# A change to a kernel

A Trainium2 kernel in raw Bass. Each change is traced through the code before it is run; then its result is given, and at the end why.

## The inputs

From the reference program:

~~~python
kernel_name = 'mk_vit_tower_d4_tok_img768_r4_8829eb'
~~~

The reference program's inputs, by name, type and shape:

~~~text
x: float32 [16, 96, 96, 3]
L0_tok_W: float32 [768, 192]
L0_tok_class_emb: float32 [1, 1, 192]
L0_tok_pos_emb: float32 [1, 37, 192]
L0_attn_g_mamba: float32 [192]
L0_attn_w_in: float32 [192, 768]
L0_attn_conv_w: float32 [384, 4]
L0_attn_conv_b: float32 [384]
L0_attn_w_xproj: float32 [384, 33]
L0_attn_w_dt: float32 [1, 384]
L0_attn_b_dt: float32 [384]
L0_attn_A_log: float32 [384, 16]
L0_attn_D_skip: float32 [384]
L0_attn_w_out: float32 [384, 192]
L0_attn_g_moe: float32 [192]
L0_attn_w_router: float32 [192, 8]
L0_attn_g_exp: float32 [8, 192]
L0_attn_w1: float32 [8, 192, 768]
L0_attn_w3: float32 [8, 192, 768]
L0_attn_w2: float32 [8, 768, 192]
L0_ffn_gate_w: float32 [8, 192]
L0_ffn_gate_b: float32 [8]
L0_ffn_w_fc: float32 [8, 768, 192]
L0_ffn_b_fc: float32 [8, 768]
L0_ffn_w_proj: float32 [8, 192, 768]
L0_ffn_b_proj: float32 [8, 192]
L1_attn_theta: float32 [96]
L1_attn_W_combine: float32 [192, 96]
L1_ffn_ln_w: float32 [192]
L1_ffn_w_router: float32 [192, 16]
L1_ffn_wi: float32 [16, 192, 768]
L1_ffn_wo: float32 [16, 768, 192]
L2_attn_norm1_w: float32 [192]
L2_attn_norm2_w: float32 [192]
L2_attn_wq: float32 [192, 512]
L2_attn_wk: float32 [192, 512]
L2_attn_wv: float32 [192, 192]
L2_attn_wo: float32 [192, 192]
L2_attn_bo: float32 [192]
L2_attn_u_param: float32 [8, 64]
L2_attn_v_param: float32 [8, 64]
L2_attn_w_pos: float32 [8, 64, 32]
L2_attn_w1: float32 [192, 384]
L2_attn_b1: float32 [384]
L2_attn_w2: float32 [384, 192]
L2_attn_b2: float32 [192]
L2_ffn_w_fc: float32 [192, 6144]
L2_ffn_w_proj: float32 [6144, 192]
L2_ffn_w_gate: float32 [192, 8]
L3_attn_w_qkv: float32 [576, 192]
L3_attn_b_qkv: float32 [576]
L3_attn_w_out: float32 [192, 192]
L3_attn_b_out: float32 [192]
L3_ffn_gate_w: float32 [192, 16]
L3_ffn_gate_b: float32 [16]
L3_ffn_fc1_w: float32 [16, 192, 384]
L3_ffn_fc1_b: float32 [16, 384]
L3_ffn_ln_w: float32 [16, 384]
L3_ffn_ln_b: float32 [16, 384]
L3_ffn_fc2_w: float32 [16, 384, 192]
L3_ffn_fc2_b: float32 [16, 192]
~~~

## The kernel

This version passes the check below. Parts that the changes do not touch are left out, as marked.

~~~python
from contextlib import ExitStack
import numpy as np
import concourse.bass as bass
from concourse import mybir
F32 = mybir.dt.float32
BF16 = mybir.dt.bfloat16
ALU = mybir.AluOpType
ACT = mybir.ActivationFunctionType
AX = mybir.AxisListType
B, T, D = 16, 37, 192
N = B * T
P = 128
NT = (N + P - 1) // P
ROWS = [min(P, N - P * t) for t in range(NT)]
FULL = sum(r == P for r in ROWS)
LASTROWS = ROWS[-1]
NPAD = NT * P
HF = N // 2
KD = D // 2
PATCH = 768
KP = PATCH // P
DI, DS, DCONV = 384, 16, 4
NC_I = DI // P
FF = 768
NCH = FF // P
# ... lines 26 to 30 left out
PAIRS = B // 2
R2 = 64 + T
# ... lines 33 to 35 left out
CPB = 3
# ... lines 37 to 43 left out
QH = 12
LH, LDK, LDV = 8, 64, 24
NPOS = 32
NREL = 2 * T - 1
CONSTS = ["ident", "before", "steps128", "iota", "own_row", "tile_no", "shared_rows", "tok_onehot", "rev_iota", "head_mask12", "head_mask8", "khead12", "khead24", "rel_basis"]
def build(nc, io, out):
    with ExitStack() as ctx:
        def sb(name, shape, dtype=F32):
            return ctx.enter_context(nc.sbuf_tensor(name, shape, dtype))
        sems = {}
        def sem(name):
            if name not in sems:
                sems[name] = ctx.enter_context(nc.semaphore(name))
            return sems[name]
# ... lines 58 to 61 left out
        xT = sb("xT", [KD + 1, 2, N])
        xTg = sb("xTg", [KD, 2, 2, N])
        hT = sb("hT", [P, NCH, N])
# ... lines 65 to 67 left out
        ECOLS = sb("ECOLS", [P, BUFS, 6])
# ... lines 69 to 81 left out
        ident = sb("ident", [P, P])
# ... lines 83 to 113 left out
        before = sb("before", [P, P], BF16)
# ... lines 115 to 118 left out
        PH = ctx.enter_context(nc.psum_tensor("PH", [P, 4, 512], F32))
        PY = ctx.enter_context(nc.psum_tensor("PY", [P, 3, 512], F32))
        PG = ctx.enter_context(nc.psum_tensor("PG", [P, 512], F32))
        wide = [PH[:, 2 * c:2 * c + 2, :].rearrange("p a b -> p (a b)") for c in range(2)]
        def halves(buf, rows=P):
            return PH[0:rows, 2 * buf:2 * buf + 2, 0:HF]
        def two(ap):
            return ap.rearrange("p (h n) -> p h n", h=2)
        def ytile(t):
            return PY[0:ROWS[t], t // 2, (t % 2) * D:(t % 2) * D + D]
        def per_tile_groups(buf):
            full = buf[:, 0:FULL, :].rearrange("p (a b) d -> p a (b d)", b=2)
            return [(PY[:, 0:FULL // 2, 0:2 * D], full), (ytile(NT - 1), buf[0:LASTROWS, NT - 1, :])]
        loads = []
        late, early = [LATE], [24400]
        def place(name, shape, group):
            if group in (1, 2):
                return sb(name, shape)
            n = int(np.prod(shape[1:]))
            at = late if group == 3 else early
            v = arena[0:shape[0], at[0]:at[0] + n]
            at[0] += n
            if len(shape) == 3:
                v = v.rearrange("p (a b) -> p a b", b=shape[2])
            return v
        def resident(name, shape, src, dst=None, group=0):
            buf = place(name, shape, group)
            loads.append((dst(buf) if dst else buf[:], src, group))
# ... lines 147 to 152 stand in the diff
        loads.append((rev[:], io["rev_iota"], 0))
        before_f = arena[:, early[0]:early[0] + P]
        early[0] += P
        loads.append((before_f, io["before"], 0))
        loads.append((steps128[:], io["steps128"], 2))
        loads.append((iota[:], io["iota"], 2))
        loads.append((own_row[:], io["own_row"], 2))
        loads.append((tile_no[:], io["tile_no"], 2))
        loads.append((shared_rows[:], io["shared_rows"], 2))
# ... lines 162 to 164 left out
        w_in = resident("w_in_s", [KD, 2, 2 * DI], kt("w_in", KD, 2, 2 * DI), group=0)
        conv_w = resident("conv_w_s", [P, NC_I, DCONV], io["conv_w"], group=1)
        conv_b = resident("conv_b_s", [P, NC_I], io["conv_b"], group=1)
        w_xproj = resident("w_xproj_s", [P, NC_I, 2 * DS + 1], kt("w_xproj", P, NC_I, 33), group=1)
# ... lines 169 to 172 left out
        w_out0 = resident("w_out0_s", [P, NC_I, D], kt("w_out", P, NC_I, D), group=1)
        g_moe = resident("g_moe_s", [KD, 2], io["g_moe"], group=2)
        gate0 = resident("gate0_s", [KD, 2, 8], kt("router0", KD, 2, 8), group=2)
        gate1 = place("gate1_s", [KD + 1, 2, 8], 2)
        loads.append((gate1[0:KD], kt("gate1", KD, 2, 8), 2))
        loads.append((gate1[KD:KD + 1, 1, :], io["gate1_b"], 2))
        b_proj = resident("b_proj_s", [8, D], io["b_proj"], group=2)
        theta = resident("theta_s", [96, 1], io["theta"], group=2)
        w_comb = resident("w_comb_s", [96, D], io["w_comb"], group=2)
        mask12 = resident("mask12_s", [3 * T, 3], io["head_mask12"], group=2)
        mask8 = resident("mask8_s", [2 * T, 2], io["head_mask8"], group=2)
        khead12 = resident("khead12_s", [96, 12], io["khead12"], group=2)
        khead24 = resident("khead24_s", [96, 6], io["khead24"], group=2)
        ln_w1 = resident("ln_w1_s", [KD, 2], io["ln_w1"], group=2)
        gate2 = resident("gate2_s", [KD, 2, 16], kt("router2", KD, 2, 16), group=2)
        norm1_w = resident("norm1_w_s", [KD, 2], io["norm1_w"], group=2)
        norm2_w = resident("norm2_w_s", [KD, 2], io["norm2_w"], group=2)
# ... lines 190 to 197 stand in the diff
        basis = resident("basis_s", [NPOS, NREL], io["rel_basis"], group=2)
        fw1 = resident("fw1_s", [KD, 2, FH], kt("L2w1", KD, 2, FH), group=2)
        fb1 = resident("fb1_s", [P, NFH], io["L2b1"], group=2)
# ... lines 201 to 211 stand in the diff
        b_fc2 = resident("b_fc2_s", [16, D], io["fc2_b"], group=2)
        ones_row = ones[0:1, :]
        NLOAD = [16 * sum(g == k for _, _, g in loads) for k in range(4)]
        def view(at, shape, rows=P):
            n = int(np.prod(shape))
            v = arena[0:rows, at:at + n]
            if len(shape) == 2:
# ... lines 219 to 221 left out
            return v, at + n
# ... lines 223 to 227 left out
        XC = hT[:, 0:NC_I, :]
        SZ = hT[:, NC_I:2 * NC_I, :]
# ... lines 230 to 233 left out
        XS, a0 = view(0, [NC_I, B, T + 3])
# ... lines 235 to 244 left out
        QT, b_ = view(0, [4, NPAD])
        KB, b_ = view(b_, [2, B, 6 * T])
        KM, _ = view(4 * NPAD, [4, B, 2 * T])
        VB, b_ = view(b_, [B, D])
        PM, b_ = view(b_, [2, QH * T])
        PTS, b_ = view(b_, [2, 512])
        OSB, b_ = view(b_, [2, D])
        OT, b_ = view(b_, [2, N])
        amax, b_ = view(b_, [2, QH])
        asum, b_ = view(b_, [2, QH])
        arinv, b_ = view(b_, [2, QH])
        CX, b2 = view(b_, [3, N], rows=96)
        QV, b2 = view(b2, [3, N], rows=P)
# ... lines 258 to 260 left out
        assert c_ == 4 * NPAD + 2 * B * 6 * T
        WR, _ = view(c_, [4, 2 * NREL])
        RSB = hT.rearrange("p a n -> p (a n)")[:, 0:2 * LH * NREL].rearrange("p (a n) -> p a n", a=2)
        w_up, w_down, YK, PLACE, EQ_BLK, IN_BLK = [], [], [], [], [], []
        for j in range(5):
            width = [2 * FF, FF, FF, FF, FH][j]
            v_, d_ = view(0, [BUFS, 2, width], rows=KD + 1)
            w_up.append(v_)
            v_, d_ = view(d_, [BUFS, CHUNKS[j], D])
            w_down.append(v_)
            kt_ = PICKS[j] * NT
            PLACE.append(arena[:, d_:d_ + kt_ * P // 2].bitcast(BF16).rearrange("p (q n) -> p q n", n=P))
            v_, e_ = view(d_ + kt_ * P // 2, [kt_, NBLK[j]])
            EQ_BLK.append(v_)
            IN_BLK.append(arena[:, e_:e_ + kt_ * NBLK[j]].bitcast(BF16).rearrange("p (q a b) -> p q a b", a=2, b=NBLK[j]))
            assert e_ + kt_ * NBLK[j] <= d_ + COPIES[j] * NT * D
            v_, d_ = view(d_, [COPIES[j], NT, D])
            YK.append(v_)
            assert d_ <= LATE
        HID = hT.rearrange("p a n -> p (a n)")[:, 0:BUFS * NCH * P].rearrange("p (s m n) -> p s m n", s=BUFS, m=NCH)
# ... lines 281 to 285 left out
        bc_dram = nc.dram_tensor("bc_rows", (2 * DS, N), F32, kind="Internal").ap()
        rel_dram = nc.dram_tensor("rel_scratch", (NPAD, LH * NREL), F32, kind="Internal").ap()
# ... lines 288 to 301 left out
        def norm_v(v, n, src, dst, eps, centred):
            for t in range(NT):
                last = v.bn_stats(stats[:, t, :], src[:, t, :])
# ... lines 305 to 315 left out
            for t in range(NT):
                if centred:
                    last = v.tensor_scalar(dst[:, t, :], src[:, t, :], meanvar[:, t, 0:1], rstd[:, t:t + 1],
                                           ALU.subtract, ALU.mult)
                else:
                    last = v.tensor_scalar(dst[:, t, :], src[:, t, :], rstd[:, t:t + 1], None, ALU.mult)
# ... lines 322 to 325 left out
        def turn_pe(pe, m, n, src):
            for t in range(NT):
                pe.wait_ge(sem("normed"), NT * n + t + 1)
                for c in range(2):
                    last = pe.transpose(wide[c][0:KD, t * P:t * P + ROWS[t]], src[0:ROWS[t], t, c * KD:(c + 1) * KD],
                                        ident[0:ROWS[t], 0:ROWS[t]])
                    if t == NT - 1:
                        last.then_inc(sem("turned"), 1)
        def turn_v(v, m, g=None):
            v.wait_ge(sem("turned"), 2 * m + 1)
            if g is None:
                v.tensor_copy(xT[0:KD, 0, :], wide[0][0:KD, 0:N]).then_inc(sem("xT_v"), 1)
            else:
                v.tensor_scalar(xT[0:KD, 0, :], wide[0][0:KD, 0:N], g[:, 0:1], None, ALU.mult).then_inc(sem("xT_v"), 1)
        def turn_act(act, m, g=None):
            act.wait_ge(sem("turned"), 2 * m + 2)
            act.activation(xT[0:KD, 1, :], wide[1][0:KD, 0:N], ACT.Copy,
                           scale=1.0 if g is None else g[:, 1:2]).then_inc(sem("xT_a"), 1)
# ... lines 344 to 346 left out
        def tokens_pe(pe):
            def token_mm(t, lhsT, rhs, start, stop):
                return pe.matmul(PY[:, t // 2, (t % 2) * D:(t % 2) * D + D], lhsT, rhs, start=start, stop=stop,
                                 skip_group_check=True)
# ... lines 351 to 358 left out
        def tokens_v(v):
            v.wait_ge(sem("tokens_ready"), 1)
            v.tensor_copy(before[:], before_f)
            v.tensor_copy(X[:, 0:FULL, :].rearrange("p (a b) d -> p a (b d)", b=2), PY[:, 0:FULL // 2, 0:2 * D])
            link(v, v.tensor_copy(X[:, NT - 1, :], PY[:, 2, 0:D]))
        DTP = [halves(1), halves(0), PY[:, 0:2, 0:HF]]
# ... lines 365 to 376 left out
        def mamba_sp(sp):
# ... lines 378 to 380 left out
            for g in range(2):
                for first in (g * DS // 2, DS + g * DS // 2):
                    rows = bc_dram[first:first + DS // 2, :].unsqueeze(0).to_broadcast([P, DS // 2, N])
                    sp.dma_start(BC[:, first:first + DS // 2, :], rows).then_inc(sem(f"bc_in{g}"), 16)
        def mamba_pe(pe):
            turn_pe(pe, 0, 1, XR)
            xT_ready(pe, 0)
            for q in range(2 * NC_I):
# ... lines 389 to 392 left out
                for h in range(2):
                    for k in range(2):
                        last = pe.matmul(PH[:, 2 * (q % 2) + h, 0:HF], w_in[:, k, q * P:(q + 1) * P],
                                         xT[0:KD, k, h * HF:(h + 1) * HF], start=(k == 0), stop=(k == 1))
# ... lines 397 to 400 left out
            for h in range(2):
                for c in range(NC_I):
                    last = pe.matmul(PH[0:33, h, 0:HF], w_xproj[:, c, :], XC[:, c, h * HF:(h + 1) * HF],
# ... lines 404 to 406 left out
            for c in range(NC_I):
                for h in range(2):
                    o = [PH[:, 2 + h, 0:HF], PH[:, h, 0:HF], PY[:, h, 0:HF]][c]
                    last = pe.matmul(o, w_dt[32:33, c * P:(c + 1) * P], PAR[32:33, h * HF:(h + 1) * HF],
                                     start=True, stop=True)
                last.then_inc(sem("dt_ready"), 1)
            for c in range(NC_I):
# ... lines 414 to 417 left out
                o = [PH[:, 2 * (c % 2) + h, 0:HF] for h in range(2)]
                pe.wait_ge(sem("xd_ready"), c + 1)
                for h in range(2):
                    pe.matmul(o[h], ident[:, :], YT[:, c, h * HF:(h + 1) * HF], start=True, stop=False,
                              skip_group_check=True)
                with pe.Fori(0, DS // 2) as i:
                    for k in range(2):
                        pe.wait_ge(sem("hc_ready"), i * 2 + (c * DS + k + 1))
                        for h in range(2):
                            last = pe.matmul(o[h], ident[:, :], HC[:, k, h * HF:(h + 1) * HF], start=False, stop=True,
                                             skip_group_check=True)
                        last.then_inc(sem("y_summed"), 1)
            pe.wait_ge(sem("y_gated"), NC_I)
            for t in range(NT):
                for c in range(NC_I):
                    last = pe.matmul(ytile(t), YT[:, c, t * P:t * P + ROWS[t]], w_out0[:, c, :],
                                     start=(c == 0), stop=(c == NC_I - 1), skip_group_check=True)
            last.then_inc(sem("mamba_out"), 1)
        def mamba_v(v):
# ... lines 437 to 443 left out
            for c in range(NC_I):
                v.wait_ge(sem("xz_ready"), c + 1)
                v.tensor_copy(XS[:, c, :, 3:].rearrange("p (h b) t -> p h b t", h=2),
                              halves(c % 2).rearrange("p h (b t) -> p h b t", t=T)).then_inc(sem("xs_moved"), 1)
# ... lines 448 to 456 left out
            v.tensor_copy(two(PAR), halves(0, 33)).then_inc(sem("params_moved"), 1)
# ... lines 458 to 489 left out
            for c in range(NC_I):
# ... lines 491 to 497 left out
                v.tensor_tensor(two(YT[:, c, :]), halves(c % 2), two(SZ[:, c, :]), ALU.mult).then_inc(sem("y_gated"), 1)
# ... lines 499 to 503 left out
        def mamba_act(act):
# ... lines 505 to 507 left out
            for c in range(NC_I):
                act.wait_ge(sem("xz_ready"), NC_I + c + 1)
                act.activation(two(SZ[:, c, :]), halves((NC_I + c) % 2), ACT.Silu).then_inc(sem("z_moved"), 1)
            for c in range(NC_I):
                act.wait_ge(sem("conv_ready"), c + 1)
                act.activation(XC[:, c, :], XCP[:, c, :], ACT.Silu, bias=conv_b[:, c:c + 1]).then_inc(sem("xc_ready"), 1)
            for c in range(NC_I):
                act.wait_ge(sem("dt_ready"), c + 1)
                act.activation(two(SP_U[:, c, :]), DTP[c], ACT.Abs, bias=b_dt[:, c:c + 1]).then_inc(sem("dt_abs"), 1)
                act.activation(two(DT[:, c, :]), DTP[c], ACT.Relu, bias=b_dt[:, c:c + 1])
            for c in range(NC_I):
                act.wait_ge(sem("dt_abs"), c + 1)
                act.activation(SP_E[:, c, :], SP_U[:, c, :], ACT.Exp, scale=-1.0).then_inc(sem("sp_exp"), 1)
# ... lines 521 to 523 left out
            for c in range(NC_I):
                act.wait_ge(sem("sp_ln"), c + 1)
                act.activation(DTP[c], two(SP_L[:, c, :]), ACT.Exp, scale=-1.0).then_inc(sem("sp_inverse"), 1)
# ... lines 527 to 529 left out
            for c in range(NC_I):
                dt = DT[:, c, :].rearrange("p (b t) -> p b t", t=T)[:, :, 1:T]
                def coefficient(s, k):
                    if not first_states(c, s):
                        act.wait_ge(sem("scanned"), s + (c * DS - 1))
                    act.activation(AB[:, k, :].rearrange("p (b t) -> p b t", t=T)[:, :, 1:T], dt, ACT.Exp,
                                   scale=AN[:, c, bass.ds(s, 1)]).then_inc(sem("ab_ready"), 1)
# ... lines 537 to 553 left out
        def gate_pe(pe, j, E, w, src, bias):
            for t in range(NT):
                for k in range(2):
                    kk = KD + 1 if bias and k == 1 else KD
                    last = pe.matmul(PG[0:ROWS[t], t * 16:t * 16 + E], src[0:kk, k, t * P:t * P + ROWS[t]],
                                     w[0:kk, k, :], start=(k == 0), stop=(k == 1), skip_group_check=True)
# ... lines 560 to 566 left out
        def gate_v(v, j, E, kind):
            pg = PG[:, 0:16 * NT].rearrange("p (t e) -> p t e", e=16)
            sc, wk_, eq = SC[:, :, 0:E], W1_[:, :, 0:E], EQ[:, :, 0:E]
            def over(ap):
                return ap.unsqueeze(2).to_broadcast([P, NT, E])
# ... lines 572 to 578 left out
            else:
                link(v, v.tensor_reduce(MX[:, 3, :], sc, AX.X, ALU.max))
                v.tensor_tensor(wk_, sc, over(MX[:, 3, :]), ALU.subtract).then_inc(sem("gate_shifted"), 1)
# ... lines 582 to 584 left out
                link(v, v.tensor_tensor(wk_, wk_, over(TOPV[:, 1, :]), ALU.mult))
# ... lines 586 to 588 left out
            for r in range(picks):
                oh = OH[:, r, :, 0:E]
                link(v, v.tensor_reduce(MX[:, r, :], wk_, AX.X, ALU.max))
                link(v, v.tensor_tensor(eq, wk_, over(MX[:, r, :]), ALU.is_equal))
                link(v, v.tensor_tensor(eq, eq, rev[:, 0:E].unsqueeze(1).to_broadcast([P, NT, E]), ALU.mult))
                link(v, v.tensor_reduce(MX[:, 3, :], eq, AX.X, ALU.max))
                link(v, v.tensor_tensor(oh, eq, over(MX[:, 3, :]), ALU.is_equal))
# ... lines 596 to 616 left out
            last = v.tensor_tensor(comb, OH[:, 0, :, 0:E], over(weight[0]), ALU.mult)
            for r in range(1, picks):
                link(v, last)
                link(v, v.tensor_tensor(eq, OH[:, r, :, 0:E], over(weight[r]), ALU.mult))
# ... lines 621 to 625 left out
        def outbias_pe(pe, n, j, E, bias):
            pe.wait_ge(sem("comb_ready"), n + 1)
            for t in range(NT):
                last = pe.transpose(wide[1][0:E, t * P:t * P + ROWS[t]], COMB[0:ROWS[t], t, 0:E],
                                    ident[0:ROWS[t], 0:ROWS[t]])
            last.then_inc(sem("comb_turned"), 1)
            pe.wait_ge(sem("combT_ready"), n + 1)
            for t in range(NT):
                last = pe.matmul(ytile(t), CT[0:E, t * P:t * P + ROWS[t]], bias[0:E, :], start=True, stop=True,
                                 skip_group_check=True)
# ... lines 636 to 656 left out
        def count_pe(pe, j, E):
# ... lines 658 to 660 left out
            pe.matmul(pg[:, 0:FULL, 0:E], before[:], m[:, 0:FULL, 0:E], start=True, stop=False, skip_group_check=True)
            pe.matmul(pg[:, FULL, 0:E], before[0:LASTROWS, :], m[0:LASTROWS, FULL, 0:E], start=False, stop=False,
                      skip_group_check=True)
            for d in range(1, NT):
                pe.matmul(pg[:, d:NT, 0:E], ones_b[:], m[:, 0:NT - d, 0:E], start=False, stop=False, skip_group_check=True)
            for t in range(NT):
                last = pe.matmul(pg[:, NT, 0:E], ones_b[0:ROWS[t], :], m[0:ROWS[t], t, 0:E], start=False,
# ... lines 668 to 731 left out
        def experts_sp(sp, j, n, src, ups):
# ... lines 733 to 737 left out
            def load_cols(e, s, done):
                rows, n = io[f"m{j}_cols"].shape[1:]
# ... lines 740 to 766 left out
            for r in range(COPIES[j]):
                sp.dma_start(XD[r * NPAD:(r + 1) * NPAD, :].rearrange("(t p) d -> p t d", p=P), src[:])\
# ... lines 769 to 826 left out
        def combine_v(v, j):
            for r in range(PICKS[j]):
                v.wait_ge(sem(f"y_back{r}"), 16 * sum(c > r for c in COPIES[0:j + 1]))
                for t in range(NT):
                    x = X[0:ROWS[t], t, :]
                    last = v.scalar_tensor_tensor(x, YK[j][0:ROWS[t], r, t, :], PW[0:ROWS[t], r, t:t + 1], x,
# ... lines 833 to 837 left out
        def turned_block(b):
            return (PG if b % 2 == 0 else PY[:, 2, :])[0:KD, 0:2 * P]
        def turn_block_pe(pe, j, b, s):
# ... lines 841 to 843 left out
            for c in range(2):
                last = pe.transpose(turned_block(s)[:, c * P:(c + 1) * P], XIN[:, s, c * KD:(c + 1) * KD], ident[:, :])
            last.then_inc(sem("rows_turned"), 1)
        def block_input(eng, j, b, s, gain):
            eng.wait_ge(sem("rows_turned"), (b + 1) + FIRST[j])
            src = turned_block(s)
            if gain is None:
                last = eng.tensor_copy(XGT[0:KD, s, :, :].rearrange("p c n -> p (c n)"), src)
            else:
                for c in range(2):
                    last = eng.tensor_scalar(XGT[0:KD, s, c, :], src[:, c * P:(c + 1) * P], gain[:, c:c + 1], None, ALU.mult)
            last.then_inc(sem("input_ready"), 1)
        def up_bank(pe, j, bank, s, at):
            for q in range(CPB):
                for c in range(2):
                    last = pe.matmul(PH[:, bank, q * P:(q + 1) * P], w_up[j][0:KD, s, c, at + q * P:at + (q + 1) * P],
                                     XGT[0:KD, s, c, :], start=(c == 0), stop=(c == 1), skip_group_check=True)
            return last
        def down_block(pe, j, b, s, ready):
# ... lines 863 to 866 left out
            for m in range(CHUNKS[j]):
                last = pe.matmul(PY[:, s % 2, 0:D], HID[:, s, m, :], w_down[j][:, s, m, :], start=(m == 0),
                                 stop=(m == CHUNKS[j] - 1))
            last.then_inc(sem("down_ready"), 1)
        def out_block(v, j, b, s):
# ... lines 872 to 874 left out
            v.tensor_copy(out_rows[:, s, :], PY[:, s % 2, 0:D])\
# ... lines 876 to 899 left out
        def experts_act(act, j, func, bias=False):
            def step(b, s):
                if bias:
                    arrived(act, "down_in", DOWN_DMAS, j, b, s)
                for h in range(2):
                    act.wait_ge(sem(f"m{j}_up"), b * 2 + (h + 1))
                    src = PH[:, 2 * (s % 2) + h, 0:CPB * P]
                    if bias:
                        for q in range(CPB):
                            m = h * CPB + q
                            last = act.activation(HID[:, s, m, :], src[:, q * P:(q + 1) * P], func,
                                                  bias=ECOLS[:, s, m:m + 1])
                    else:
                        last = act.activation(HID[:, s, h * CPB:(h + 1) * CPB, :].rearrange("p m n -> p (m n)"), src, func)
# ... lines 914 to 960 left out
        def moe0_act(act):
# ... lines 962 to 964 left out
            def step(b, s):
                for h in range(2):
# ... lines 967 to 969 left out
                    act.activation(SIL[:, h, 0:CPB * P], PH[:, 2 * h, 0:CPB * P], ACT.Silu).then_inc(sem("m0_silu"), 1)
# ... lines 971 to 973 left out
        def moe0_v(v):
# ... lines 975 to 978 left out
            for c in range(2):
                last = v.tensor_scalar(xTg[:, 1, c, :], xT[0:KD, c, :], g_moe[:, c:c + 1], None, ALU.mult)
# ... lines 981 to 991 left out
            def products(b, s):
                for h in range(2):
                    v.wait_ge(sem("m0_upb"), b * 2 + (h + 1))
                    v.wait_ge(sem("m0_silu"), b * 2 + (h + 1))
                    v.tensor_tensor(HID[:, s, h * CPB:(h + 1) * CPB, :].rearrange("p m n -> p (m n)"),
                                    PH[:, 2 * h + 1, 0:CPB * P], SIL[:, h, 0:CPB * P], ALU.mult).then_inc(sem("m0_hid"), 1)
# ... lines 998 to 1012 left out
        def moe1_pe(pe):
            turn_pe(pe, 2, 3, XN)
            xT_ready(pe, 2)
            gate_pe(pe, 1, 8, gate1, xT, True)
# ... lines 1017 to 1020 left out
        def moe1_act(act):
            turn_act(act, 2)
            gate_act(act, 1, SOFT_PAIR)
            experts_act(act, 1, ACT.Gelu_apprx_tanh, bias=True)
# ... lines 1025 to 1032 left out
        def moe2_pe(pe):
            turn_pe(pe, 4, 6, XR)
            xT_ready(pe, 4)
            gate_pe(pe, 2, 16, gate2, xT, False)
# ... lines 1037 to 1053 left out
        def moe3_pe(pe):
            turn_pe(pe, 7, 10, XN)
            xT_ready(pe, 7)
            gate_pe(pe, 3, 8, gate3, xT, False)
# ... lines 1058 to 1071 left out
        def m4_up(pe, b, s):
# ... lines 1073 to 1076 left out
            for c in range(2):
                kk = KD + c
                last = pe.matmul(PH[:, s % 2, 0:FH], XGT[0:kk, s, c, :], w_up[4][0:kk, s, c, :],
                                 start=(c == 0), stop=(c == 1))
            last.then_inc(sem("m4_up"), 1)
        def m4_turn(pe, b, s):
# ... lines 1083 to 1085 left out
            for m in range(NFH):
                last = pe.transpose(PH[:, 2 + s % 2, m * P:(m + 1) * P], HG[:, s, m * P:(m + 1) * P], ident[:, :])
# ... lines 1088 to 1108 left out
        def m4_hidden(v, b, s):
            arrived(v, "down_in", DOWN_DMAS, 4, b, s)
            v.wait_ge(sem("m4_turned"), b + 1)
            for m in range(NFH):
                last = v.tensor_scalar(HID[:, s, m, :], PH[:, 2 + s % 2, m * P:(m + 1) * P], ECOLS[:, s, m:m + 1],
                                       ECOLS[:, s, NFH + m:NFH + m + 1], ALU.mult, ALU.add)
            last.then_inc(sem("m4_hid"), 1)
        def moe4_pe(pe):
            turn_pe(pe, 9, 12, XN)
            xT_ready(pe, 9)
            gate_pe(pe, 4, 16, gate4, xT, True)
# ... lines 1120 to 1140 left out
        def moe4_act(act):
# ... lines 1142 to 1144 left out
            def input_(b, s):
                act.wait_ge(sem("rows_turned"), (b + 1) + FIRST[4])
                act.activation(XGT[0:KD, s, :, :].rearrange("p c n -> p (c n)"), turned_block(s), ACT.Copy)\
                    .then_inc(sem("input_ready"), 1)
            def gelu(b, s):
                act.wait_ge(sem("m4_up"), b + 1)
                act.activation(HG[:, s, :], PH[:, s % 2, 0:FH], ACT.Gelu).then_inc(sem("m4_gelu"), 1)
# ... lines 1152 to 1190 left out
        HEADS, HG_, DV = [12, 8, 12], [3, 2, 3], [8, 24, 16]
        ESCALE = [float(8) ** -0.5, float(LDK) ** -0.5, 1.0]
        GROUPS = 4
        def rows_of(s):
            return 64 if s == 0 else T
        def scores_pe(pe, a, p):
            if p >= 2:
                pe.wait_ge(sem("at_sub"), 8 * a + p - 1)
            S = PH[:, p % 2, :]
            for s in range(2):
                b, r = 2 * p + s, rows_of(s)
                o = S[64 * s:64 * s + r, :]
                if a == 0:
                    last = pe.matmul(o[:, 0:QH * T], QT[0:96, 0, b * T:b * T + r],
                                     KB[0:96, :, :, :].rearrange("p c b n -> p (c b n)")[:, b * QH * T:(b + 1) * QH * T],
                                     start=True, stop=True, skip_group_check=True)
                elif a == 1:
                    for c in range(4):
                        last = pe.matmul(o[:, 2 * c * T:2 * (c + 1) * T], QT[:, c, b * T:b * T + r],
                                         KM[:, c, b, :], start=True, stop=True, skip_group_check=True)
                else:
                    for c in range(2):
                        last = pe.matmul(o[:, c * 6 * T:(c + 1) * 6 * T], QT[0:96, c, b * T:b * T + r],
                                         KB[0:96, c, b, :], start=True, stop=True, skip_group_check=True)
            last.then_inc(sem("at_scores"), 1)
        def values_pe(pe, a, p):
            if p >= 1:
                pe.wait_ge(sem("at_vb"), 8 * a + p)
            hg, w = HG_[a], HEADS[a] * DV[a]
            for s in range(2):
# ... lines 1221 to 1235 stand in the diff
            pe.wait_ge(sem("at_exp"), 8 * a + p + 1)
            if p >= 2:
                pe.wait_ge(sem("at_pts"), 8 * a + p - 1)
            g = HG_[a] * T
            for q in range(GROUPS):
                last = pe.transpose(PH[0:g, 2 + p % 2, q * P:q * P + R2], PM[0:R2, p % 2, q * g:(q + 1) * g],
                                    ident[0:R2, 0:R2])
            last.then_inc(sem("at_pt"), 1)
        def mix_pe(pe, a, p):
            pe.wait_ge(sem("at_pts"), 8 * a + p + 1)
            pe.wait_ge(sem("at_vb"), 8 * a + p + 1)
# ... lines 1247 to 1258 stand in the diff
            if p >= 1:
                pe.wait_ge(sem("at_ot"), 8 * a + p)
            for c in range(1 if a == 0 else 2):
                last = pe.transpose(PG[0:96, c * P:c * P + R2], OSB[0:R2, p % 2, c * 96:(c + 1) * 96], ident[0:R2, 0:R2])
# ... lines 1263 to 1275 stand in the diff
                if p < PAIRS:
                    values_pe(pe, a, p)
                    scores_pe(pe, a, p)
                if 0 <= p - 1 < PAIRS:
                    turn_probs_pe(pe, a, p - 1)
                if 0 <= p - 2 < PAIRS:
                    mix_pe(pe, a, p - 2)
# ... lines 1283 to 1285 left out
        def pairs_v(v, a):
            H, hg, dv = HEADS[a], HG_[a], DV[a]
# ... lines 1288 to 1290 left out
            def over(ap, n):
                return ap.unsqueeze(2).to_broadcast([R2, H, n])
            for p in range(PAIRS + 2):
                if p < PAIRS:
                    v.wait_ge(sem("at_values"), 8 * a + p + 1)
                    for s in range(2):
                        last = v.tensor_tensor(
                            VB[0:hg * T, 2 * p + s, 0:H * dv].rearrange("p (g h d) -> p g h d", g=GROUPS, h=hg),
                            PY[0:hg * T, 2, s * D:s * D + H * dv].rearrange("p (g h d) -> p g h d", g=GROUPS, h=hg),
                            mask[:, :].unsqueeze(1).unsqueeze(3).to_broadcast([hg * T, GROUPS, hg, dv]), ALU.mult)
# ... lines 1301 to 1304 left out
                    S, M = PH[0:R2, p % 2, 0:H * T], PM[0:R2, p % 2, 0:H * T]
                    if a == 1:
                        v.wait_ge(sem("rel_in"), 16 * B)
                        link(v, v.tensor_tensor(M, S, RB8[0:R2, p, :], ALU.add))
                        S = M
                    link(v, v.tensor_reduce(amax[0:R2, p % 2, 0:H], heads(S), AX.X, ALU.max))
                    v.tensor_tensor(heads(M), heads(S), over(amax[0:R2, p % 2, 0:H], T), ALU.subtract)\
                        .then_inc(sem("at_sub"), 1)
                if 0 <= p - 1 < PAIRS:
                    q = p - 1
                    v.wait_ge(sem("at_exp"), 8 * a + q + 1)
                    link(v, v.tensor_reduce(asum[0:R2, q % 2, 0:H], heads(PM[0:R2, q % 2, 0:H * T]), AX.X, ALU.add))
                    link(v, v.reciprocal(arinv[0:R2, q % 2, 0:H], asum[0:R2, q % 2, 0:H]))
                if 0 <= p - 2 < PAIRS:
                    q = p - 2
# ... lines 1320 to 1328 stand in the diff
                if p < PAIRS:
                    M = PM[0:R2, p % 2, 0:HEADS[a] * T]
                    act.wait_ge(sem("at_sub"), 8 * a + p + 1)
                    act.activation(M, M, ACT.Exp, scale=ESCALE[a]).then_inc(sem("at_exp"), 1)
                if 0 <= p - 1 < PAIRS:
                    q = p - 1
# ... lines 1335 to 1337 left out
                    act.activation(PTS[0:g, q % 2, :].rearrange("p (q r) -> p q r", q=GROUPS)[:, :, 0:R2],
                                   PH[0:g, 2 + q % 2, :].rearrange("p (q r) -> p q r", q=GROUPS)[:, :, 0:R2],
                                   ACT.Copy).then_inc(sem("at_pts"), 1)
                if 0 <= p - 3 < PAIRS:
                    q = p - 3
                    act.wait_ge(sem("at_turned"), 8 * a + q + 1)
                    for c in range(nc_):
                        last = act.activation(
                            OT[0:96, c, q * 2 * T:(q + 1) * 2 * T].rearrange("p (s j) -> p s j", s=2),
                            PG[0:96, c * P:(c + 1) * P].rearrange("p (s j) -> p s j", s=2)[:, :, 0:T], ACT.Copy)
                    last.then_inc(sem("at_ot"), 1)
        def project_pe(pe, a, w, bias):
# ... lines 1350 to 1360 stand in the diff
        C2 = float(np.float32(np.round((TWO_PI - C1) * 2 ** 20) / 2 ** 20))
        C3 = TWO_PI - C1 - C2
        ROUND = 1.5 * 2 ** 23
        XTH = CX.rearrange("p a n -> p (a n)")[:, 0:N + 1]
        KTH = QV.rearrange("p a n -> p (a n)")[0:96, 0:N + 1]
        SINS = QV.rearrange("p a n -> p (a n)")[0:96, N + 1:2 * N + 2]
        def cos_pe(pe):
# ... lines 1368 to 1374 stand in the diff
            act.activation(SINS, XTH, ACT.Sin).then_inc(sem("sines"), 1)
            act.wait_ge(sem("q_made"), 1)
            repeat_act(act, 0)
            pairs_act(act, 0)
        def cos_v(v):
            norm_v(v, 4, X, XN, 1e-5, True)
            turn_v(v, 3)
            xT_ready(v, 3)
            v.tensor_copy(XTH[:, 0:N], xT[0:96, 0, :])
# ... lines 1384 to 1392 left out
            v.tensor_scalar(QT[0:96, 0, 0:N], SINS[:, 0:N], cth[:, 0:1], None, ALU.mult).then_inc(sem("q_made"), 1)
            v.wait_ge(sem("q_made"), 1)
            v.tensor_tensor(KB[0:96].rearrange("p c b n -> p (c b n)").rearrange("p (b h j) -> p b h j", b=B, h=QH),
                            QT[0:96, 0, 0:N].rearrange("p (b j) -> p b j", j=T).unsqueeze(2).to_broadcast([96, B, QH, T]),
                            khead12[:, :].unsqueeze(1).unsqueeze(3).to_broadcast([96, B, QH, T]), ALU.mult)\
# ... lines 1398 to 1403 left out
        def rel_pe(pe):
            turn_pe(pe, 5, 8, XR)
            xT_ready(pe, 5)
            for c in range(4):
                last = pe.matmul(PG[:, c * P:c * P + NREL], wposT[:, c * P:(c + 1) * P], basis[:, :], start=True, stop=True,
                                 skip_group_check=True)
            last.then_inc(sem("wr_ready"), 1)
            for q in range(8):
# ... lines 1412 to 1414 left out
                for h in range(2):
                    for k in range(2):
                        last = pe.matmul(PH[:, 2 * (q % 2) + h, 0:HF], w[:, k, c * P:(c + 1) * P],
                                         xT[0:KD, k, h * HF:(h + 1) * HF], start=(k == 0), stop=(k == 1))
                last.then_inc(sem("qk_ready"), 1)
            pe.wait_ge(sem("wr_moved"), 1)
            for t in range(NT):
                pe.wait_ge(sem("qk_moved"), 8)
                if t >= 2:
                    pe.wait_ge(sem("rel_moved"), t - 1)
                for c in range(4):
                    o = PH[0:ROWS[t], 2 * (t % 2) + c // 2, (c % 2) * 2 * NREL:(c % 2 + 1) * 2 * NREL]
                    last = pe.matmul(o, QV8[:, c, t * P:t * P + ROWS[t]], WR[:, c, :],
                                     start=True, stop=True, skip_group_check=True)
# ... lines 1429 to 1435 stand in the diff
                if m >= 2:
                    pe.wait_ge(sem("ffn_hid"), m - 1)
                for h in range(2):
                    for c in range(2):
                        last = pe.matmul(PH[:, 2 * (m % 2) + h, 0:HF], fw1[:, c, m * P:(m + 1) * P],
                                         xT[0:KD, c, h * HF:(h + 1) * HF], start=(c == 0), stop=(c == 1))
                last.then_inc(sem("ffn_up"), 1)
            for m in range(NFH):
                pe.wait_ge(sem("ffn_hid"), m + 1)
                for t in range(NT):
                    pe.matmul(ytile(t), hT[:, m, t * P:t * P + ROWS[t]], fw2[:, m, :], start=(m == 0 and t % 2 == 0),
                              stop=False, skip_group_check=True)
            for t in range(NT):
                last = pe.matmul(ytile(t), ones_row[0:1, 0:ROWS[t]], fb2[0:1, :], start=False, stop=True,
                                 skip_group_check=True)
            last.then_inc(sem("ffn_out"), 1)
        def rel_act(act):
            turn_act(act, 5, norm1_w)
            for q in range(4):
                act.wait_ge(sem("qk_ready"), q + 1)
                act.activation(two(QV8[:, q, 0:N]), halves(q % 2), ACT.Identity, bias=v_par[:, q:q + 1]).then_inc(sem("qv_moved"), 1)
# ... lines 1457 to 1460 left out
            for m in range(NFH):
                act.wait_ge(sem("ffn_up"), m + 1)
                act.activation(two(hT[:, m, :]), halves(m % 2), ACT.Gelu, bias=fb1[:, m:m + 1]).then_inc(sem("ffn_hid"), 1)
        def rel_v(v):
            norm_v(v, 7, X, XN, 1e-5, True)
            v.wait_ge(sem("normed"), 8 * NT)
            norm_v(v, 8, XN, XR, 1e-5, False)
# ... lines 1468 to 1473 stand in the diff
            for z in range(2):
                last = v.tensor_copy(WR[64 * z:64 * z + 64, :, z * NREL:(z + 1) * NREL],
                                     PG[64 * z:64 * z + 64, :].rearrange("p (c r) -> p c r", c=4)[:, :, 0:NREL])
            last.then_inc(sem("wr_moved"), 1)
            for q in range(8):
                v.wait_ge(sem("qk_ready"), q + 1)
                if q < 4:
                    v.wait_ge(sem("qv_moved"), q + 1)
                    v.tensor_scalar(two(QT[:, q, 0:N]), halves(q % 2), u_par[:, q:q + 1], None, ALU.add).then_inc(sem("qk_moved"), 1)
                else:
                    for z in range(2):
                        last = v.tensor_copy(
                            KM[64 * z:64 * z + 64, q - 4, :, z * T:(z + 1) * T].rearrange("p (h b) j -> p h b j", h=2),
                            halves(q % 2)[64 * z:64 * z + 64].rearrange("p h (b j) -> p h b j", j=T))
                    last.then_inc(sem("qk_moved"), 1)
            for t in range(NT):
# ... lines 1490 to 1492 left out
                v.tensor_copy(RSB[0:ROWS[t], t % 2, :].rearrange("p (a n) -> p a n", a=2),
                              PH[0:ROWS[t], 2 * (t % 2):2 * (t % 2) + 2, 0:4 * NREL]).then_inc(sem("rel_moved"), 1)
# ... lines 1495 to 1502 left out
        def rel_sp(sp):
            for t in range(NT):
                sp.wait_ge(sem("rel_moved"), t + 1)
                sp.dma_start(rel_dram[t * P:t * P + ROWS[t], :], RSB[0:ROWS[t], t % 2, :]).then_inc(sem(f"rel_out{t % 2}"), 16)
# ... lines 1507 to 1509 left out
            for b in range(B):
                src = bass.AP(tensor=rel_dram.tensor, offset=b * T * LH * NREL + T - 1,
                              ap=[[LH * NREL - 1, T], [NREL, LH], [1, T]])
                sp.dma_start(RB8[64 * (b % 2):64 * (b % 2) + T, b // 2, :].rearrange("p (h j) -> p h j", j=T), src)\
                    .then_inc(sem("rel_in"), 16)
        def plain_pe(pe):
            pe.wait_ge(sem("weights3"), NLOAD[3])
            turn_pe(pe, 8, 11, XN)
            xT_ready(pe, 8)
            for q in range(4):
                if q >= 2:
# ... lines 1521 to 1551 stand in the diff
            link(v, add_to(v, X, X))
        @block.sync
        def _(sp):
            for g in range(KP // 2):
                k = slice(2 * g, 2 * g + 2)
                sp.dma_start(patches[:, k, :], io["patches"][:, k, :]).then_inc(sem(f"patches_in{g}"), 16)
                sp.dma_start(tokW[:, k, :], kt("tokW", P, KP, D)[:, k, :]).then_inc(sem(f"patches_in{g}"), 16)
            def load_group(group):
                for dst, src, g in loads:
                    if g == group:
                        sp.dma_start(dst, src).then_inc(sem(f"weights{g}"), 16)
# ... lines 1563 to 1589 left out
        def _(v):
            v.memset(xT[KD:KD + 1, :, :], 1.0)
# ... lines 1592 to 1620 left out
        def _(p):
            p.memset(zeros[:], 0.0).then_inc(sem("zeros"), 1)
            p.wait_ge(sem("zeros"), 1)
            p.dma_start(YD.rearrange("(b p) d -> p b d", p=P), zeros[:].unsqueeze(1).to_broadcast([P, 4 * NT, D]))\
# ... lines 1625 to 1642 left out
def prepare(i):
# ... lines 1644 to 1646 left out
    x = f["x"].reshape(B, 6, 16, 6, 16, 3).transpose(2, 4, 5, 0, 1, 3).reshape(PATCH, B, T - 1)
    pt = np.zeros((PATCH, NPAD), np.float32)
    pt[:, :N].reshape(PATCH, B, T)[:, :, 1:] = x
# ... lines 1650 to 1658 left out
    a["ident"] = np.eye(P, dtype=np.float32)
# ... lines 1660 to 1670 left out
    a["khead24"] = np.kron(np.eye(6), np.ones((16, 1))).astype(np.float32)
# ... lines 1672 to 1702 left out
    a["w_comb"] = c(f["L1_attn_W_combine"].T)
# ... lines 1704 to 1708 left out
    a["wq"], a["wk"], a["wv"], a["wo"] = (f[L + k] for k in ("wq", "wk", "wv", "wo"))
    a["bo"] = f[L + "bo"][None]
# ... lines 1711 to 1721 left out
    a["wqkv"] = c(f[L + "w_qkv"].T)
    a["bqk"] = colsof(f[L + "b_qkv"][:2 * D], KD)
    a["bv"] = f[L + "b_qkv"][None, 2 * D:]
    a["wo3"] = c(f[L + "w_out"].T)
    a["bo3"] = f[L + "b_out"][None]
# ... lines 1727 to 1734 left out
def kernel(**inputs):
# ... lines 1736 to 1740 left out
    io = {k[3:]: nc.dram_tensor(k, v.shape, _mybir.dt.from_np(v.dtype), kind="ExternalInput").ap()
# ... lines 1742 to 1745 left out
    return r.results[0]["out_0"].reshape(B, T, D)
~~~

## The check

Each version is built for the chip and then run in the instruction-level simulator with its race detector on. The run must end, and the outputs must be finite and agree with the reference within bounds. A version can fail by a data race, a semaphore race, a deadlock, NaN or inf, wrong values, a read of memory that it has not written, or a refusal by the build. The simulator fills memory that was never written with NaN and refuses most reads of bytes that still belong to an earlier tile.

## Change 1, to the kernel above

~~~diff
--- before.py
+++ after.py
@@ -147,6 +147,11 @@
             return buf
         def kt(name, p, k, n):
             return io[name].rearrange("(k p) n -> p k n", p=p)
+        def with_bias(name, n, matrix, bias, at, group):
+            w = place(name, [KD + 1, 2, n], group)
+            loads.append((w[0:KD], kt(matrix, KD, 2, n), group))
+            loads.append((w[KD:KD + 1, 1, at], bias, group))
+            return w
         def cols(name, p):
             return io[name]
         loads.append((ident[:], io["ident"], 0))
@@ -190,8 +195,7 @@
         wq = resident("wq_s", [KD, 2, LH * LDK], kt("wq", KD, 2, 512), group=2)
         wk = resident("wk_s", [KD, 2, LH * LDK], kt("wk", KD, 2, 512), group=2)
         wv = resident("wv_s", [KD, 2, D], kt("wv", KD, 2, D), group=2)
-        wo = resident("wo_s", [KD, 2, D], kt("wo", KD, 2, D), group=2)
-        bo = resident("bo_s", [1, D], io["bo"], group=2)
+        wo = with_bias("wo_s", D, "wo", io["bo"], slice(0, D), 2)
         u_par = resident("u_par_s", [P, 4], io["u_param"], group=2)
         v_par = resident("v_par_s", [P, 4], io["v_param"], group=2)
         wposT = resident("wposT_s", [NPOS, LH * LDK], io["w_posT"], group=2)
@@ -201,11 +205,10 @@
         fw2 = resident("fw2_s", [P, NFH, D], kt("L2w2", P, NFH, D), group=2)
         fb2 = resident("fb2_s", [1, D], io["L2b2"], group=2)
         gate3 = resident("gate3_s", [KD, 2, 8], kt("gate3", KD, 2, 8), group=2)
-        wqkv = resident("wqkv_s", [KD, 2, 3 * D], kt("wqkv", KD, 2, 3 * D), group=3)
+        wqkv = with_bias("wqkv_s", 3 * D, "wqkv", io["bv"], slice(2 * D, 3 * D), 3)
         bqk = resident("bqk_s", [KD, 4], io["bqk"], group=2)
-        bv = resident("bv_s", [1, D], io["bv"], group=2)
-        wo3 = resident("wo3_s", [KD, 2, D], kt("wo3", KD, 2, D), group=3)
-        bo3 = resident("bo3_s", [1, D], io["bo3"], group=2)
+        bk_head = sb("bk_head", [96, 2, 6])
+        wo3 = with_bias("wo3_s", D, "wo3", io["bo3"], slice(0, D), 3)
         gate4 = place("gate4_s", [KD + 1, 2, 16], 2)
         loads.append((gate4[0:KD], kt("gate4", KD, 2, 16), 2))
         loads.append((gate4[KD:KD + 1, 1, :], io["gate4_b"], 2))
@@ -1221,15 +1224,13 @@
                 b = 2 * p + s
                 o = PY[0:hg * T, 2, s * D:s * D + w]
                 if a == 0:
-                    last = pe.matmul(o, REP(a, 0)[:, b, :], ident[0:96, 0:96], start=True, stop=True,
+                    last = pe.matmul(o, REP(a, 0)[0:96, b, :], ident[0:96, 0:96], start=True, stop=True,
                                      skip_group_check=True)
                 else:
                     for c in range(2):
                         w_ = wv[:, c, :] if a == 1 else wqkv[:, c, 2 * D:3 * D]
-                        last = pe.matmul(o, REP(a, c)[:, b, :], w_, start=(c == 0), stop=(a == 1 and c == 1),
-                                         skip_group_check=True)
-                    if a == 2:
-                        last = pe.matmul(o, ones_row[0:1, 0:hg * T], bv[0:1, :], start=False, stop=True,
+                        kk = KD + 1 if a == 2 and c == 1 else KD
+                        last = pe.matmul(o, REP(a, c)[0:kk, b, :], w_[0:kk], start=(c == 0), stop=(c == 1),
                                          skip_group_check=True)
             last.then_inc(sem("at_values"), 1)
         def turn_probs_pe(pe, a, p):
@@ -1247,12 +1248,9 @@
             if p >= 2:
                 pe.wait_ge(sem("at_osb"), 8 * a + p - 1)
             g, w = HG_[a] * T, HG_[a] * DV[a]
-            for s in range(2):
-                b, r = 2 * p + s, rows_of(s)
-                for q in range(GROUPS):
-                    last = pe.matmul(PY[64 * s:64 * s + r, p % 2, q * w:(q + 1) * w],
-                                     PTS[0:g, p % 2, q * P + 64 * s:q * P + 64 * s + r],
-                                     VB[0:g, b, q * w:(q + 1) * w], start=True, stop=True, skip_group_check=True)
+            for q in range(GROUPS):
+                last = pe.matmul(PY[0:R2, p % 2, 2 * q * w:2 * (q + 1) * w], PTS[0:g, p % 2, q * P:q * P + R2],
+                                 VB[0:g, 2 * p:2 * p + 2, q * w:(q + 1) * w], start=True, stop=True, skip_group_check=True)
             last.then_inc(sem("at_o"), 1)
         def turn_out_pe(pe, a, p):
             pe.wait_ge(sem("at_osb"), 8 * a + p + 1)
@@ -1263,13 +1261,14 @@
             last.then_inc(sem("at_turned"), 1)
         def REP(a, c):
             n, at = B * HG_[a] * T, 2 * LH * NREL if a == 1 else 0
-            flat = hT[0:96].rearrange("p a n -> p (a n)")[:, at + c * n:at + (c + 1) * n]
+            flat = hT[0:97].rearrange("p a n -> p (a n)")[:, at + c * n:at + (c + 1) * n]
             return flat.rearrange("p (b n) -> p b n", b=B)
         def repeat_act(act, a):
             for c in range(1 if a == 0 else 2):
-                src = (QT[0:96, 0, 0:N] if a == 0 else xT[0:96, c, :]).rearrange("p (b j) -> p b j", j=T)
-                act.activation(REP(a, c).rearrange("p b (g j) -> p b g j", j=T),
-                               src.unsqueeze(2).to_broadcast([96, B, HG_[a], T]), ACT.Copy).then_inc(sem("at_rep"), 1)
+                kk = KD + 1 if a == 2 and c == 1 else KD
+                src = (QT[0:kk, 0, 0:N] if a == 0 else xT[0:kk, c, :]).rearrange("p (b j) -> p b j", j=T)
+                act.activation(REP(a, c)[0:kk].rearrange("p b (g j) -> p b g j", j=T),
+                               src.unsqueeze(2).to_broadcast([kk, B, HG_[a], T]), ACT.Copy).then_inc(sem("at_rep"), 1)
         def pairs_pe(pe, a):
             pe.wait_ge(sem("at_rep"), [1, 3, 5][a])
             for p in range(PAIRS + 3):
@@ -1320,9 +1319,14 @@
                     v.wait_ge(sem("at_o"), 8 * a + q + 1)
                     if q >= 2:
                         v.wait_ge(sem("at_turned"), 8 * a + q - 1)
-                    v.tensor_tensor(OSB[0:R2, q % 2, 0:H * dv].rearrange("p (h d) -> p h d", d=dv),
-                                    PY[0:R2, q % 2, 0:H * dv].rearrange("p (h d) -> p h d", d=dv),
-                                    over(arinv[0:R2, q % 2, 0:H], dv), ALU.mult).then_inc(sem("at_osb"), 1)
+                    o = PY[0:R2, q % 2, 0:2 * H * dv].rearrange("p (g s h d) -> p g s h d", g=GROUPS, s=2, h=hg)
+                    osb = OSB[0:R2, q % 2, 0:H * dv].rearrange("p (g h d) -> p g h d", g=GROUPS, h=hg)
+                    scale = arinv[0:R2, q % 2, 0:H].rearrange("p (g h) -> p g h", g=GROUPS).unsqueeze(3)\
+                        .to_broadcast([R2, GROUPS, hg, dv])
+                    for s in range(2):
+                        rows = slice(0, 64) if s == 0 else slice(64, R2)
+                        last = v.tensor_tensor(osb[rows], o[rows, :, s], scale[rows], ALU.mult)
+                    last.then_inc(sem("at_osb"), 1)
         def pairs_act(act, a):
             g, nc_ = HG_[a] * T, 1 if a == 0 else 2
             for p in range(PAIRS + 3):
@@ -1350,11 +1354,9 @@
             for t in range(NT):
                 n = 1 if a == 0 else 2
                 for c in range(n):
-                    last = pe.matmul(ytile(t), OT[0:96, c, t * P:t * P + ROWS[t]], w[0:96, c, :] if n > 1 else w[:, :],
-                                     start=(c == 0), stop=(bias is None and c == n - 1), skip_group_check=True)
-                if bias is not None:
-                    last = pe.matmul(ytile(t), ones_row[0:1, 0:ROWS[t]], bias[0:1, :], start=False, stop=True,
-                                     skip_group_check=True)
+                    kk = KD + 1 if bias and c == 1 else KD
+                    last = pe.matmul(ytile(t), OT[0:kk, c, t * P:t * P + ROWS[t]], w[0:kk, c, :] if n > 1 else w[:, :],
+                                     start=(c == 0), stop=(c == n - 1), skip_group_check=True)
             last.then_inc(sem("projected"), 1)
         TWO_PI = 2 * np.pi
         C1 = 6.28125
@@ -1368,7 +1370,7 @@
             turn_pe(pe, 3, 4, XN)
             pe.wait_ge(sem("q_ready"), 1)
             pairs_pe(pe, 0)
-            project_pe(pe, 0, w_comb, None)
+            project_pe(pe, 0, w_comb, False)
         def cos_act(act):
             turn_act(act, 3)
             act.wait_ge(sem("angles"), 1)
@@ -1429,7 +1431,7 @@
                 last.then_inc(sem("rel_ready"), 1)
             pe.wait_ge(sem("rel_moved"), NT)
             pairs_pe(pe, 1)
-            project_pe(pe, 1, wo, bo)
+            project_pe(pe, 1, wo, True)
             turn_pe(pe, 6, 9, XR)
             xT_ready(pe, 6)
             for m in range(NFH):
@@ -1468,6 +1470,7 @@
             turn_v(v, 5, norm1_w)
             v.memset(KM[:], 0.0)
             v.memset(WR[:], 0.0)
+            v.memset(OT[KD:KD + 1, 1, :], 1.0)
             v.memset(RB8[32:64], 0.0).then_inc(sem("rel_clear"), 1)
             v.wait_ge(sem("rel_clear"), 1)
             v.wait_ge(sem("wr_ready"), 1)
@@ -1521,31 +1524,45 @@
                     pe.wait_ge(sem("pqk_moved"), q - 1)
                 for h in range(2):
                     for k in range(2):
-                        last = pe.matmul(PH[0:96, 2 * (q % 2) + h, 0:HF], wqkv[:, k, q * 96:(q + 1) * 96],
+                        last = pe.matmul(PH[0:96, 2 * (q % 2) + h, 0:HF], wqkv[0:KD, k, q * 96:(q + 1) * 96],
                                          xT[0:KD, k, h * HF:(h + 1) * HF], start=(k == 0), stop=(k == 1))
                 last.then_inc(sem("pqk_ready"), 1)
             pe.wait_ge(sem("pqk_moved"), 4)
+            pe.wait_ge(sem("pkeys_act"), 2)
             pairs_pe(pe, 2)
-            project_pe(pe, 2, wo3, bo3)
+            project_pe(pe, 2, wo3, True)
+        def key_rows(q):
+            return halves(q % 2, 96).rearrange("p h (b j) -> p h b j", j=T)
+        def head_keys(q, h):
+            return KB[0:96, q - 2, :, h * T:(h + 1) * T].rearrange("p (h b) j -> p h b j", h=2)
         def plain_act(act):
             turn_act(act, 8)
+            act.wait_ge(sem("bk_ready"), 1)
+            for q in range(2, 4):
+                act.wait_ge(sem("pqk_ready"), q + 1)
+                for h in range(3, 6):
+                    last = act.activation(head_keys(q, h), key_rows(q), ACT.Identity, bias=bk_head[:, q - 2, h:h + 1],
+                                          scale=khead24[:, h:h + 1])
+                last.then_inc(sem("pkeys_act"), 1)
             xT_ready(act, 8)
             repeat_act(act, 2)
             pairs_act(act, 2)
         def plain_v(v):
             norm_v(v, 11, X, XN, 1e-5, True)
             turn_v(v, 8)
+            v.memset(OT[KD:KD + 1, 1, :], 1.0)
+            for c in range(2):
+                last = v.tensor_scalar(bk_head[:, c, :], khead24[:, :], bqk[:, 2 + c:3 + c], None, ALU.mult)
+            last.then_inc(sem("bk_ready"), 1)
             for q in range(4):
                 v.wait_ge(sem("pqk_ready"), q + 1)
                 if q < 2:
                     last = v.tensor_scalar(two(QT[0:96, q, 0:N]), halves(q % 2, 96), bqk[:, q:q + 1], float(16) ** -0.5,
                                            ALU.add, ALU.mult)
                 else:
-                    for h in range(6):
-                        last = v.tensor_scalar(
-                            KB[0:96, q - 2, :, h * T:(h + 1) * T].rearrange("p (h b) j -> p h b j", h=2),
-                            halves(q % 2, 96).rearrange("p h (b j) -> p h b j", j=T),
-                            bqk[:, q:q + 1], khead24[:, h:h + 1], ALU.add, ALU.mult)
+                    for h in range(3):
+                        last = v.tensor_scalar(head_keys(q, h), key_rows(q), bqk[:, q:q + 1], khead24[:, h:h + 1],
+                                               ALU.add, ALU.mult)
                 last.then_inc(sem("pqk_moved"), 1)
             pairs_v(v, 2)
             v.wait_ge(sem("projected"), 3)
~~~

### Trace

1. Hunks in order.
- `with_bias`: places a [97, 2, n] weight and queues two loads, the matrix in rows 0..95 and the bias in row 96 of chunk 1.
- `wo` (group 2), `wqkv` and `wo3` (group 3, arena from `LATE`) use it. `bo_s`, `bv_s`, `bo3_s` go; `bk_head` [96, 2, 6] comes.
- `values_pe`: the bias matmul becomes row 96 of chunk 1 for a = 2.
- `mix_pe`: one matmul per group writes both batches side by side, `PY` banks 0/1.
- `REP` and `repeat_act`: up to 97 rows.
- `pairs_v`: two `tensor_tensor`, rows 0..63 and 64..100.
- `project_pe`: bias from `OT` row 96; three call sites.
- `rel_v`, `plain_v`: memset of `OT[KD:KD+1, 1, :]`.
- `plain_pe`, `plain_act`, `plain_v`: keys split, heads 0..2 on Vector and 3..5 on Scalar; semaphores `bk_ready`, `pkeys_act`.

2. Loads. `w[KD:KD+1, 1, at]` is [1, 192] for all three, and `io["bo"]`, `io["bv"]`, `io["bo3"]` are [1, 192]. `NLOAD` is counted from `loads` afterwards, so group 3 goes from two loads (32) to four (64), and `pe.wait_ge(sem("weights3"), NLOAD[3])` follows. Row 96 of `wqkv` is filled only in chunk 1, columns 384..575. Is another part of that row read? The q/k matmuls now slice `wqkv[0:KD, ...]`, and the values take `2 * D:3 * D` with 97 rows only at c = 1. No unfilled byte is touched. Column sizes are unchanged; three 768-byte tensors leave and 48 bytes arrive.

3. Values, a = 2. `REP(2, 1)` is columns 1776..3551 of `hT`, which has 6 × 592 = 3552, so it fits. Row 96 must hold ones. `repeat_act` copies `xT[0:97, 1, :]`, whose row 96 is set by `v.memset(xT[KD:KD+1, :, :], 1.0)`; the printed turns write only rows 0..95. The matmul contracts 97 rows, the last of them against `bv`. `stop` falls on c = 1. For a = 0 and 1 the slices stay at 96, so `hT` row 96 is not read there.

4. Mixing. For a = 0, w = 24 and the output ends at column 192; for a = 1 and 2, w = 48 and it ends at 384, inside one bank of 512. `PTS` columns q·128..q·128+100 are all written by the Copy over `0:R2`. `VB[0:g, 2 * p:2 * p + 2, ...]` is written for both s before `at_vb`. At p = 0, 3 and 7 the banks are 0, 1, 1; for p = 3, `at_osb` ≥ 8a + 2 is pair 1's read of bank 1. The output is [101, 2w] and the moving operand [g, 2, w]: equal element counts, with different ranks. The printed lines do not show whether the builder objects, so no finding rests on that.

5. Normalisation. `"p (g s h d)"` gives offset 2qw + s·w + h·dv + d, which is what the matmul wrote. Row blocks start at partitions 0 and 64 in all operands. Only `o` is in PSUM. The second instruction alone increments `at_osb`, keeping one per pair; the first precedes it on Vector, whose queue the Trainium skill's PSUM page describes as strict FIFO. Layout and count agree.

6. Projection. `OT` spans arena columns 15032..16215; row 96 of chunk 1 is set to 1.0 in `rel_v` and again in `plain_v` after moe3 reused the arena. `pairs_act` writes rows 0..95 only. PE gets past the memset through `wr_moved` in one phase and `pqk_moved` in the other. With `bias` False and n = 1, kk stays 96. This closes.

7. Key arithmetic. Vector computes (x + b)·m; Scalar computes x·m + b·m with `bk_head[:, c, :]` = khead24 · bqk column 2 + c. These are equal. `bk_ready` orders the write before Scalar's read. The `KB` columns of heads 0..2 and 3..5 are disjoint.

8. Waits in the plain phase. PE issues q = 0 and 1, then q = 2 after `pqk_moved` ≥ 1 and q = 3 after ≥ 2. Scalar waits for `bk_ready`, which Vector raises before its loop, then for `pqk_ready` 3 and 4. No cycle forms. Before scores overwrite `PH`, PE waits for `pqk_moved` 4 and `pkeys_act` 2, so both readers of both buffers have finished.

9. Who reads `PH` during q = 2? Vector waits for `pqk_ready` ≥ 3 and reads `key_rows(2)`, which is `PH[0:96, 0:2, 0:296]`. Scalar waits for `pqk_ready` ≥ 3 and reads the same `key_rows(2)`: banks 0 and 1, partitions 0..95. Is there an edge between the two engines? `bk_ready` was raised earlier; `pqk_moved` and `pkeys_act` are waited on only by PE. Nothing keeps them apart, and one increment releases both. For q = 3 the same holds on banks 2 and 3.

10. The Trainium skill's page "PSUM — Partial Sum Buffer" says that two different engines on one bank and 32-partition quadrant at once raise `PSUM_COLLISION`, a Scalar read against a Vector read included, and that colliding reads mostly return wrong data. Three quadrants of two banks are shared here. The older code had Vector alone read these buffers. In `rel_v`, where both engines read `halves(q % 2)`, `v.wait_ge(sem("qv_moved"), q + 1)` orders them. The new pair has no such line. As plain byte accesses, two reads do not conflict, so the failure depends on the detector treating read against read as a bank conflict.

11. Weighing. Weights, bias rows, mixing layout, memsets and PE's waits hold. The one fault found is the unordered Scalar and Vector reads of the same `PH` banks in `plain_act` and `plain_v`, released by the same increment. The forecast is a bank conflict reported there, with real doubt about whether two reads are reported.

Verdict before the run: it fails with a data race (chance of passing: 47 in 100).

### Result

The version failed with a data race.

~~~text
PsumBankConflict: PSUM bank conflict (core 0): Activation READ(PH) and the earlier DVE READ(PH) both use PSUM bank 0, partitions 0-31, and nothing orders them: the earlier instruction is DVE instruction #985 and engine Activation is only synchronized with DVE instructions through #981.
Prior Instruction I-7311 : DVE TensorScalarPtr out=[dt.float32@arena_set+2634:[[28000, 96], [222, 16], [1, 37]]] in=[dt.float32@PH_set:[[2048, 96], [512, 2], [1, 296]], dt.float32@bqk_s_set+2:[[4, 96], [1, 1]], dt.float32@khead24_s_set+2:[[6, 96], [1, 1]]] op0=AluOpType.add reverse0=False op1=AluOpType.mult reverse1=False apply_transpose=False is_tensor_scalar_addr=False is_scalar_tensor_tensor=False is_tensor_tensor_scan=False negate_second_output=False  update:S[pqk_moved]++1
Current Instruction I-8555 : ACT Activation wait:S[pqk_ready]>=3 out=[dt.float32@arena_set+2671:[[28000, 96], [222, 16], [1, 37]]] in=[dt.float32@PH_set:[[2048, 96], [512, 2], [1, 296]], dt.float32@bk_head_set+3:[[12, 96], [1, 1]], dt.float32@khead24_s_set+3:[[6, 96], [1, 1]], 0] func=ActivationFunctionType.Identity 
~~~

## Trying a fix

Steps 9 and 10 found this fault. The message's Activation I-8555, released by `pqk_ready` >= 3, reads `PH` bank 0 for head 3. DVE I-7311 (#985), whose update is `pqk_moved`, reads that bank; Activation's knowledge of DVE ends at #981. The loop's q = 3 pass repeats the slip on banks 2 and 3. A repair can order Scalar after Vector per buffer; `pqk_moved` already counts exactly that.

~~~diff
--- before.py
+++ after.py
@@ -1541,4 +1541,5 @@
             for q in range(2, 4):
                 act.wait_ge(sem("pqk_ready"), q + 1)
+                act.wait_ge(sem("pqk_moved"), q + 1)
                 for h in range(3, 6):
                     last = act.activation(head_keys(q, h), key_rows(q), ACT.Identity, bias=bk_head[:, q - 2, h:h + 1],
~~~

Scalar now reads banks 0 and 1 after the third `pqk_moved` and banks 2 and 3 after the fourth, so each buffer has one reader at a time. Vector never waits for Scalar's keys inside this loop, and PE needs only counts 1 and 2 to issue q = 2 and 3, so no cycle forms. PE still waits for `pkeys_act` 2 before the scores. What remains is a hidden second fault in the 97-row values or projection, which the trace found sound. Chance of passing: 88 in 100.

The patched version passed the check.

The run confirms that Scalar's new wait on `pqk_moved` closes the reported conflict and that no second fault shows in the check; the patched version was not run on a chip. It cures the fault and keeps the split of the heads. It gives up only Scalar reading a buffer beside Vector: Scalar's q = 2 keys may still overlap Vector's q = 3. The opposite order, Vector waiting on `pkeys_act`, is another place to mend.

## Why change 1 failed

The rule comes from the message and the Trainium skill's PSUM page: two engines on one bank and 32-partition quadrant collide, reads against reads included.

In the original kernel Vector alone read these key buffers, so they needed no edge between the two engines.

A chip would be harmed if the reads overlap in time: the page reports error 1004 and mostly wrong data in colliding readers. The message does not report the same conflict for q = 3; it is read from the code.

The trace in hindsight. Steps 9 and 10 decided it, and their banks, partitions and three quadrants recount correctly. The doubt left in steps 10 and 11, whether two reads are reported, is settled: READ against READ is named. The rank question of step 4 was left to the builder's behaviour; the failing version evidently built, and the patched version passes with that matmul unchanged, so it is accepted. The trace named no second fault beyond the q = 3 repeat, which the patched version also orders.

To carry over. When PSUM evacuation is split between Vector and Scalar, check that no accesses of the two engines to one bank and quadrant are left unordered: split them by bank or by quadrant, or put a semaphore between them, since disjoint outputs and read-only access do not help.
